# A change to a kernel

A Trainium2 kernel in raw Bass. Each change is traced through the code before it is run; then its result is given, and at the end why.

## The inputs

The reference program's inputs, by name, type and shape:

~~~text
x: float32 [32, 64, 256]
ctx_1024: float32 [32, 1601, 256]
L0_xattn_Wq: float32 [256, 256]
L0_xattn_Wk: float32 [256, 256]
L0_xattn_Wv: float32 [256, 256]
L0_attn_Wq: float32 [256, 64]
L0_attn_Wk: float32 [256, 64]
L0_attn_Wv: float32 [256, 256]
L0_ffn_w1: float32 [1024, 256]
L0_ffn_conv_w: float32 [1024, 1, 3]
L0_ffn_conv_b: float32 [1024]
L0_ffn_w2: float32 [256, 1024]
L1_xattn_W_kv: float32 [256, 512]
L1_xattn_W_q: float32 [256, 256]
L1_xattn_W_proj: float32 [256, 256]
L1_xattn_b_proj: float32 [256]
L1_attn_Wq: float32 [16, 16, 16]
L1_attn_Wk: float32 [16, 16, 16]
L1_attn_Wv: float32 [16, 16, 16]
L1_attn_W_O: float32 [256, 256]
L1_ffn_router_w: float32 [8, 256]
L1_ffn_gate_w: float32 [8, 1024, 256]
L1_ffn_up_w: float32 [8, 1024, 256]
L1_ffn_down_w: float32 [8, 256, 1024]
~~~

## The kernel

This version passes the check below. Parts that the changes do not touch are left out, as marked.

~~~python
from contextlib import ExitStack
import concourse.bass as bass
from concourse import mybir
ALU = mybir.AluOpType
ACT = mybir.ActivationFunctionType
F32 = mybir.dt.float32
F32R = mybir.dt.float32r
I32 = mybir.dt.int32
BF16 = mybir.dt.bfloat16
AX = mybir.AxisListType.X
P = 128
B, S, D = 32, 64, 256
NK = 1601
NKP = NK + 1
TILES = B * S // P
KT = D // P
KEY_TILES = -(-NK // P)
LAST_KEYS = NK - (KEY_TILES - 1) * P
HEADS, HD = 16, 16
PAIRS = HEADS // 2
HPT = P // HD
HID = 1024
HT = HID // P
EXPERTS = 8
CHUNK = 512
CHUNKS = B * S // CHUNK
TPC = CHUNK // P
BPC = CHUNK // S
UJ = HT // 2
UW = 2 * KT * UJ * P + UJ * D
UP_GATE = 2 * KT * UJ * P
SLOT_TILE = 256
SUBS = SLOT_TILE // P
SLOT_TILES = (2 * B * S - EXPERTS) // SLOT_TILE + EXPERTS
UNITS = 2 * SLOT_TILES
ROW = D + 4
RAWS = 3
TOKEN_BUFS = 3
VW = HD + 1
EPS = 1e-5
MASKED = -1e30
# ... lines 42 to 55 stand in the diff
HPQ = HEADS // QUARTERS
WEIGHTS = dict(sq=64, sk=64, sv=D, cq=D, hq=P, hk=P, hv=P, router=EXPERTS)
A_WEIGHTS = ("sq", "sk", "sv")
def at_head(h):
    return (2 * (h // 4 % 2) + h // 8) * 4 * S + h % 4 * S
def keys_of(t):
    return P if t < KEY_TILES - 1 else LAST_KEYS
class Tally:
    def __init__(self, **per):
        self.base, self.done, self.trip, self.per = 0, 0, None, per
        self.rate = 0
    def up(self, n=1):
        self.done += n
        return self.now()
    def now(self, less=0):
        fixed = self.base + self.done - less
        return fixed if self.trip is None else self.trip * self.rate + fixed
    def enter(self, phase, trip, first=0):
        self.rate = self.per.get(phase, 0)
        self.base, self.done, self.trip = self.base + self.done - first * self.rate, 0, trip
    def leave(self, phase, trips, first=0):
        assert self.done == self.rate, (phase, self.done, self.rate)
        self.base, self.done, self.trip = self.base + (first + trips) * self.rate, 0, None
def build(nc, io, out):
    ctx = ExitStack()
    with ctx:
        def sb(name, shape, dt=F32):
            return ctx.enter_context(nc.sbuf_tensor(name, shape, dt))
        def sem(name):
            return ctx.enter_context(nc.semaphore(name))
        x = sb("x", [P, TILES, D])
        ident = sb("ident", [P, P])
# ... lines 88 to 97 left out
        w = {n: sb("w_" + n, [P, KT, width]) for n, width in WEIGHTS.items() if n not in A_WEIGHTS}
# ... lines 99 to 105 left out
        cat = sb("cat", [P, D])
        attn_ch = sb("attn_ch", [P, KT, P])
        shift = sb("shift", [P, HEADS * S // 2], BF16)
        m8 = sb("m8", [P, 4, 32])
# ... lines 110 to 131 left out
        inc_et = sb_m("inc_et", [P, EXPERTS, TILES])
        place = sb_m("place", [P, TILES, EXPERTS])
        mask = sb_m("mask", [P, TILES, EXPERTS])
        slot_f = sb_m("slot_f", [P, 2, TILES])
        slot_i = sb_m("slot_i", [P, 2, TILES], I32)
        tile_no = sb_m("tile_no", [P, SLOT_TILES])
        past = sb_m("past", [P, EXPERTS + 1, SLOT_TILES])
        chosen = sb_m("chosen", [P, EXPERTS, SLOT_TILES])
        expert_f = sb_m("expert_f", [P, SLOT_TILES])
        expert_u = sb_m("expert_u", [P, SLOT_TILES], I32)
        tile_gate = sb_m("tile_gate", [P, SLOT_TILES])
        spans = sb_m("spans", [P, 3 * EXPERTS])
        rt = sb_m("rt", [P, 5 * TILES * EXPERTS])
        rsmall = sb_m("rsmall", [P, 56])
        moments_m = sb_m("moments_m", [P, TILES, 6])
        mv_m = sb_m("mv_m", [P, TILES, 2])
        rstd_m = sb_m("rstd_m", [P, 2, TILES])
        xnT_m = [sb_m(f"xnT_m{n}", [P, KT, P]) for n in range(TPC)]
        phase_m.close()
        phase_b, sb_b = scope()
        ctx_raw = sb_b("ctx_raw", [P, NKP])
        ctx_hi = sb_b("ctx_hi", [P, KT, NKP], F32R)
        ctx_lo = sb_b("ctx_lo", [P, KT, NKP], F32R)
        vals = sb_b("vals", [P, 2, KEY_TILES * HEADS * VW + HD])
        k_hi = sb_b("k_hi", [P, 2, KT, NKP], F32R)
        k_lo = sb_b("k_lo", [P, 2, KT, NKP], F32R)
        probs = sb_b("probs", [P, PROBS, HEADS * S])
        qbd_hi = sb_b("qbd_hi", [P, 2, KT, HPT * S], F32R)
        qbd_lo = sb_b("qbd_lo", [P, 2, KT, HPT * S], F32R)
        q_hi = sb_b("q_hi", [P, KT, P], F32R)
        q_lo = sb_b("q_lo", [P, KT, P])
# ... lines 163 to 169 stand in the diff
        attn4 = sb_b("attn4", [P, 4, P])
        phase_b.close()
        ctxT = sb("ctxT", [P, 2, KT * NKP])
        ctxN = sb("ctxN", [P, 2, KEY_TILES, D])
        work = sb("work", [P, 2, KT * NKP])
        hq_buf = sb("hq_buf", [P, 2048])
        identb = sb("identb", [P, P], BF16)
        big = sb("big", [P, 4096])
        w_a = {n: sb("w_" + n, [P, KT, width]) for n, width in WEIGHTS.items() if n in A_WEIGHTS}
        w.update(w_a)
        fold = sb("fold", [P, KT, D])
        vout = sb("vout", [P, KT, D])
        convw = sb("convw", [P, HT, 3])
        convb = sb("convb", [P, HT])
        w1q = sb("w1q", [P, KT, HID], BF16)
        w2q = sb("w2q", [P, HT, D], BF16)
        stat_s = sb("stat_s", [P, 6])
        mv_s = sb("mv_s", [P, 2])
        rstd_s = sb("rstd_s", [P, 2])
        moments_f = sb("moments_f", [P, TPC, 6])
        mv_f = sb("mv_f", [P, TPC, 2])
        rstd_f = sb("rstd_f", [P, 2, TPC])
        PS = ctx.enter_context(nc.psum_tensor("PS", [P, 8 * 512], F32))
        slots_d = nc.dram_tensor("slots_d", (SLOT_TILES * SLOT_TILE, ROW), F32).ap()
        sum_d = nc.dram_tensor("sum_d", (B * S + SLOT_TILE, D), F32).ap()
        def bank(n, width=512, rows=slice(0, P), at=0):
            return PS[rows, 512 * n + at:512 * n + at + width]
        ctxTv = ctxT[:, :, :].rearrange("p b (k n) -> p b k n", k=KT)
        ctxNf = ctxN[:, :, :, :].rearrange("p b t n -> p (b t n)")
        probsA = big[:, 0:NK]
        probsAT = big[:, 1664:1664 + KEY_TILES * P].rearrange("p (t q) -> p t q", q=P)
        qkT = big[:, 3328:3584].rearrange("p (k t) -> p k t", k=KT)
        att = cat[:, :]
# ... lines 203 to 229 left out
        def vals_of(n, t):
            all_of = vals[:, n, 0:KEY_TILES * HEADS * VW].rearrange("p (t h d) -> p t h d", h=HEADS, d=VW)
# ... lines 232 to 240 left out
        S_ = {n: sem(n) for n in """
# ... lines 242 to 244 left out
            qk_ps qk_ready scores_ps nmax_ready probsA_ready pT_ps pT_ready av_ps att_ready attT_ps attT_ready outA_ps x_done
# ... lines 246 to 248 left out
            wkv_hi_ready wkv_lo_ready ctx_hi_ready ctx_lo_ready proj_ps k_raw_ready k_hi_ready k_lo_ready v_ready mx_ps mx_red m8_ready m8T_ps shift_ready
            qB_ps qB_ready q_hi_ready q_lo_ready qbd_hi_ready qbd_lo_ready sc_ps pr_ready pv_done sums_ready den_ps cp_zero cp_in ones_ready attn_ready
            po_ps sqkv_ps sqkv_ready skbd_ready s4_ps s4_masked p4_ready p4T_ps p4T_ready o4_ps cat_ready wo_ps
# ... lines 252 to 275 left out
        def _(sp):
# ... lines 277 to 293 left out
            for h in range(HEADS):
                g, j = divmod(h, 4)
                sp.dma_start(w_cp4[32 * j:32 * j + HD, g, :], io["w_cp"][h % HPT * HD:h % HPT * HD + HD, h // HPT, :]).then_inc(s.cp_in, 16)
            for a in range(KT):
                if a:
                    sp.wait_ge(s.ctx_lo_ready, a * CTX_PARTS)
                sp.dma_start(ctx_raw[:, :], io["ctxT"][0, :, a * NKP:(a + 1) * NKP]).then_inc(s.ctxB_in, 16)
                if not a:
                    sp.wait_ge(s.x_done, XDONE_F)
                    sp.dma_start(wkv_raw, io["w_kv"]).then_inc(s.wkv_in, 16)
            sp.wait_ge(s.ids_ready, 4)
            for k in range(SUBS):
                sp.dma_start(slots_d.rearrange("(i s p) c -> s p i c", s=SUBS, p=P)[k],
                             pad_rows[:, k, None, :].broadcast_to([P, SLOT_TILES, ROW])).then_inc(s.pads_in, 16)
            with sp.Fori(1, B) as n:
                for a in range(KT):
                    sp.wait_ge(s.ctx_lo_ready, n * (KT * CTX_PARTS) + a * CTX_PARTS)
                    sp.dma_start(ctx_raw[:, :], io["ctxT"][bass.ds(n, 1), :, a * NKP:(a + 1) * NKP].rearrange("b p n -> (b p) n"))\
                      .then_inc(s.ctxB_in, 16)
            sp.wait_ge(s.x_done, XDONE_B)
# ... lines 314 to 343 left out
        def _(g):
# ... lines 345 to 354 left out
            g.memset(m8[:, :, :], 0.0).then_inc(s.consts_ready, 1)
# ... lines 356 to 388 left out
            def rsqrt_tiles(mv, rstd, tiles):
                g.wait_ge(s.ln_var, var.up(tiles))
                g.tensor_tensor(rstd[:, 0, :], mv[:, :, 1], eps[:, 0:1].broadcast_to([P, tiles]), ALU.add).then_inc(s.pool_step, 1)
                g.wait_ge(s.pool_step, step.up())
                g.tensor_tensor(rstd[:, 1, :], rstd[:, 0, :], neghalf[:, 0:1].broadcast_to([P, tiles]), ALU.pow).then_inc(s.ln_rstd, 1)
# ... lines 394 to 409 left out
            rows = Tally(F=2)
            with g.Fori(0, CHUNKS) as c:
                enter("F", c)
                hsc.enter("F", c)
                rows.enter("F", c)
# ... lines 415 to 422 left out
                g.wait_ge(s.rows_ready, rows.up(2))
# ... lines 424 to 429 left out
            scp = Tally(B=2 * KEY_TILES)
# ... lines 431 to 433 left out
            def split_keys(n):
                for p, (_, a, chunk) in enumerate(K_PIECES):
                    c, width = PROJ_CHUNKS[chunk]
                    g.wait_ge(s.k_hi_ready, kp.up())
                    g.tensor_tensor(k_lo[:, n, a, c:c + width], k_raw[p % 2][:, 0:width], k_hi[:, n, a, c:c + width].bitcast(F32),
                                    ALU.subtract).then_inc(s.k_lo_ready, 1)
            def split_ctx(part):
                a, half = divmod(part, CTX_PARTS)
                cols = slice(half * (NKP // CTX_PARTS), (half + 1) * (NKP // CTX_PARTS))
                g.wait_ge(s.ctx_hi_ready, ctp.up())
                g.tensor_tensor(ctx_lo[:, a, cols], ctx_raw[:, cols], ctx_hi[:, a, cols].bitcast(F32), ALU.subtract).then_inc(s.ctx_lo_ready, 1)
            def spread_queries(b):
                for to, part, done in ((qbd_hi, q_hi[:, :, :].bitcast(F32), s.qbd_hi_ready), (qbd_lo, q_lo[:, :, :], s.qbd_lo_ready)):
                    g.tensor_tensor(to[:, b, :, :].rearrange("p a (h q) -> p a h q", h=HPT),
                                    part[:, :, None, b * S:b * S + S].broadcast_to([P, KT, HPT, S]),
                                    head_of[:, None, :, None].broadcast_to([P, KT, HPT, S]), ALU.mult).then_inc(done, 1)
            def split_queries():
# ... lines 451 to 453 left out
                g.wait_ge(s.q_lo_ready, qb.now())
            def spread_keys(q):
                a, h = divmod(q * HPQ, HPT)
                if q >= 2:
                    g.wait_ge(s.s4_ps, s4p.up())
                g.tensor_tensor(skbd[q % 2], skT[:, a, None, :].broadcast_to([P, HPQ, P]),
                                head_of[:, h:h + HPQ, None].broadcast_to([P, HPQ, P]), ALU.mult).then_inc(s.skbd_ready, 1)
            def pool_pair(first, last):
                if not first:
                    g.wait_ge(s.sc_ps, scp.now())
# ... lines 464 to 480 left out
                if not last:
# ... lines 482 to 488 left out
                    g.wait_ge(s.sc_ps, scp.now() + KEY_TILES)
                    spread_queries(0)
                scp.up(2 * KEY_TILES)
# ... lines 492 to 495 left out
            for part in range(KT * CTX_PARTS):
                split_ctx(part)
            split_keys(0)
            for part in range(KT * CTX_PARTS):
                split_ctx(part)
# ... lines 501 to 543 left out
        def _(act):
            names = dict(xn_ps=dict(A=1, B=2, M=TPC), xs_ps=dict(A=1), qk_ps=dict(A=1), nmax=dict(A=1), attT=dict(A=1), qkv=dict(A=1),
                         snmax=dict(A=1), spT=dict(A=1),
                         xqT=dict(F=TPC), rows=dict(F=2), conv=dict(F=HT),
                         proj=dict(B=2 * len(PIECES)), sc=dict(B=2 * KEY_TILES), pv=dict(B=2),
# ... lines 549 to 572 left out
            def copy_qkv():
                act.wait_ge(s.qkv_ps, T["qkv"].up())
                act.copy(qk_s, bank(1, 256, slice(0, 64), 256)).then_inc(s.qkv_ready, 1)
# ... lines 576 to 583 left out
            def act_pair_a(first, last):
# ... lines 585 to 587 left out
                act.activation(probsA, PS[:, 2048:2048 + NK], ACT.Exp, bias=small[:, 1:2], scale=1 / 16,
# ... lines 589 to 612 left out
            with act.Fori(0, CHUNKS) as c:
# ... lines 614 to 618 left out
                act.wait_ge(s.rows_ps, T["rows"].up())
# ... lines 620 to 623 left out
                act.wait_ge(s.rows_ps, T["rows"].up())
                act.copy(rowscale, bank(5)).then_inc(s.rows_ready, 1)
            leave("F", CHUNKS)
            def evac(piece, n):
# ... lines 628 to 631 left out
                if kind == "k":
                    c, width = PROJ_CHUNKS[b]
                    p = pieces_evac[0] - 1
                    if p >= 2:
                        act.wait_ge(s.k_lo_ready, T["k_lo"].now() + p - 1)
                    act.copy(k_raw[p % 2][:, 0:width], bank(at, width)).then_inc(s.k_raw_ready, 1)
                    act.copy(k_hi[:, n, a, c:c + width], bank(at, width)).then_inc(s.k_hi_ready, 1)
                elif b - a == 2:
                    act.copy(vals_of(n, slice(a, b))[:, :, :, 0:HD], bank(at).rearrange("p (t h d) -> p t h d", h=HEADS, d=HD)).then_inc(s.v_ready, 1)
                else:
                    act.copy(vals_of(n, a)[0:LAST_KEYS, :, 0:HD], bank(at, D, slice(0, LAST_KEYS)).rearrange("p (h d) -> p h d", d=HD)).then_inc(s.v_ready, 1)
            def round_ctx(part):
                a, half = divmod(part, CTX_PARTS)
                cols = slice(half * (NKP // CTX_PARTS), (half + 1) * (NKP // CTX_PARTS))
                if half == 0:
# ... lines 647 to 677 left out
            def act_pair(first, last):
                for b in range(2):
# ... lines 680 to 688 left out
                    for t in range(KEY_TILES):
                        g = b * KEY_TILES + t
                        rows = slice(0, keys_of(t))
                        act.wait_ge(s.sc_ps, T["sc"].up())
                        act.activation(probs[rows, t % PROBS, :], PS[rows, 1024 * (t % 2):1024 * (t % 2) + 1024],
# ... lines 694 to 709 left out
            for part in range(KT * CTX_PARTS):
                round_ctx(part)
# ... lines 712 to 715 left out
            for part in range(KT * CTX_PARTS):
                round_ctx(part)
# ... lines 718 to 751 left out
            def round_hidden(m):
                u, pair = divmod(m, 2)
# ... lines 754 to 756 left out
                act.copy(h_hi[u % 2][:, 2 * pair:2 * pair + 2, :], hidden[m % 2][:, :, :]).then_inc(s.h_hi_ready, 1)
# ... lines 758 to 774 left out
        def _(pe):
            names = dict(xn=dict(A=1, B=2, M=TPC), xnT=dict(A=1, B=2, M=TPC), xs=dict(A=1), xsT=dict(A=1), qk=dict(A=1), probsA=dict(A=1), pT=dict(A=4),
                         att=dict(A=1), attT=dict(A=1), qkv=dict(A=2), sp=dict(A=1), spT=dict(A=1),
                         xq=dict(F=TPC), xqT=dict(F=TPC), diag=dict(F=2), h_scaled=dict(F=HT), hmax=dict(F=1), hq=dict(F=HT),
                         k_sb=dict(B=2 * len(K_PIECES)), v_sb=dict(B=2 * len(V_PIECES)), mx=dict(B=2 * MAX_UNITS), m8=dict(B=2), shift=dict(B=8),
                         qbd=dict(B=2), pr=dict(B=2 * KEY_TILES),
                         attn=dict(B=2), sums=dict(B=2), sqkv=dict(B=3), skbd=dict(B=QUARTERS), s4_masked=dict(B=QUARTERS), p4=dict(B=QUARTERS * HPQ), p4T=dict(B=QUARTERS),
                         cat=dict(B=QUARTERS), x_done=dict(A=2, F=TPC, B=3),
# ... lines 783 to 817 left out
            def project_s():
                pe.wait_ge(s.xsT_ready, T["xsT"].up())
                for n, m in enumerate(("sq", "sk")):
                    for k in range(KT):
                        pe.matmul(bank(1, P, slice(0, 64), 256 + n * P), w[m][:, k, :], xsT[:, k, :], start=k == 0, stop=k == KT - 1)
# ... lines 823 to 831 left out
            def weigh_s():
                pe.wait_ge(s.spT_ready, T["spT"].up())
                pe.matmul(bank(2, D, at=256), pT_s, v_s, start=True, stop=True).then_inc(s.so_ps, 1)
                T["x_done"].up()
            def pe_pair_a(first, last):
                pe.wait_ge(s.qk_ready, T["qk"].up())
                pe.wait_ge(s.ctxT_in, T["ctx"].up(16))
                for n, (c, width) in enumerate(KEY_CHUNKS):
                    for k in range(KT):
                        for b in range(2):
                            mm = pe.matmul(bank(4 + n, width, slice(b * S, b * S + S)), qkT[:, k, b * S:b * S + S],
                                           ctxTv[:, b, k, c:c + width], start=k == 0, stop=k == KT - 1)
# ... lines 844 to 848 left out
                for t in range(KEY_TILES):
                    to = (5, 6, 7, 0)[t // 4]
                    mm = pe.transpose(bank(to, P, slice(0, keys_of(t)), (t % 4) * P), probsA[:, t * P:t * P + keys_of(t)], ident[:, :])
                    if t % 4 == 3 or t == KEY_TILES - 1:
# ... lines 853 to 855 left out
                pe.wait_ge(s.ctxN_in, T["ctx"].now())
                for t in range(KEY_TILES):
                    if t % 4 == 0:
                        pe.wait_ge(s.pT_ready, T["pT"].up())
                    rows = slice(0, keys_of(t))
                    for b in range(2):
                        mm = pe.matmul(bank(4, D, slice(b * S, b * S + S)), probsAT[rows, t, b * S:b * S + S], ctxN[rows, b, t, :],
                                       start=t == 0, stop=t == KEY_TILES - 1)
# ... lines 864 to 880 left out
                T["x_done"].up()
# ... lines 882 to 897 left out
            with pe.Fori(0, CHUNKS) as c:
# ... lines 899 to 927 left out
                for k in range(TPC):
                    if k >= 2:
                        pe.wait_ge(s.x_done, T["x_done"].up())
                    for j in range(HT):
                        mm = pe.matmul(bank(6 + k % 2, D), hq[:, j, k * P:k * P + P], w2q[:, j, :], start=j == 0, stop=j == HT - 1)
                    mm.then_inc(s.o_ps, 1)
                T["x_done"].up(2)
            leave("F", CHUNKS)
            count = [0]
            def project(piece, n):
                kind, a, b = piece
                at = 6 - count[0] % 2
                count[0] += 1
                p = count[0] - 1
                if p >= 2 and p - 2 < len(K_PIECES):
                    pe.wait_ge(s.k_hi_ready, T["k_sb"].now() + p - 1)
                elif p >= 2:
                    pe.wait_ge(s.v_ready, T["v_sb"].now() + p - 1 - len(K_PIECES))
                if kind == "k":
                    c, width = PROJ_CHUNKS[b]
                    cols = slice(a * P, a * P + P)
                    for k in range(KT):
                        pe.matmul(bank(at, width), wkv_hi[:, k, cols], ctx_hi[:, k, c:c + width], start=k == 0, stop=False)
                        pe.matmul(bank(at, width), wkv_hi[:, k, cols], ctx_lo[:, k, c:c + width], start=False, stop=False)
                        mm = pe.matmul(bank(at, width), wkv_lo[:, k, cols], ctx_hi[:, k, c:c + width], start=False, stop=k == KT - 1)
                else:
                    for t in range(a, b):
                        rows = slice(0, keys_of(t))
                        keys = slice(t * P, t * P + keys_of(t))
                        to = bank(at, D, rows, (t - a) * D)
                        for k in range(KT):
                            pe.matmul(to, ctx_hi[:, k, keys], wkv_hi[:, k, D:2 * D], start=k == 0, stop=False)
                            pe.matmul(to, ctx_hi[:, k, keys], wkv_lo[:, k, D:2 * D], start=False, stop=False)
# ... lines 961 to 974 stand in the diff
                pe.wait_ge(s.pr_ready, T["pr"].up())
                for g in range(4):
                    for j in range(4):
                        h = 4 * g + j
                        mine = (t * HEADS + h) * VW
                        mm = pe.matmul(bank(4, S, slice(32 * j, 32 * j + 32), g * S), vals[rows, n, mine:mine + 32],
                                       probs[rows, t % PROBS, at_head(h):at_head(h) + S],
                                       start=t == 0 and g == 0, stop=t == KEY_TILES - 1, skip_group_check=True)
                if t == KEY_TILES - 1:
                    mm.then_inc(s.pv_done, 1)
            def end_batch(n, fin):
                pe.wait_ge(s.sums_ready, T["sums"].up())
                if n == 0 and fin:
                    pe.wait_ge(s.p4T_ready, T["p4T"].now() + 1)
                pe.matmul(bank(7, D), spread[:, :, :].rearrange("p j d -> p (j d)"), sums_sb[:, :], start=True, stop=True).then_inc(s.den_ps, 1)
            def finish(g):
                if g == 0:
                    pe.wait_ge(s.attn_ready, T["attn"].up(2))
                    pe.wait_ge(s.cp_in, 16 * HEADS)
                    for k in range(4):
                        mm = pe.matmul(bank(7, D), attn4[:, k, :], w_cp4[:, k, :], start=k == 0, stop=k == 3)
                    mm.then_inc(s.po_ps, 1)
                if g == 2:
                    transpose_xn(7)
                if g == 3:
                    pe.wait_ge(s.v_ready, T["v_sb"].now())
                    pe.wait_ge(s.xnT_ready, T["xnT"].up())
                    for n, m in enumerate(("hq", "hk")):
                        for a in range(KT):
                            pe.matmul(bank(7, P, at=(2 * n + a) * P), w[m][:, a, :], xnT[:, a, :], start=True, stop=True)
                    for a in range(KT):
                        mm = pe.matmul(bank(6, P, at=a * P), xnT[:, a, :], w["hv"][:, a, :], start=True, stop=True)
                    mm.then_inc(s.sqkv_ps, 1)
                if g in (4, 6, 8, 10):
                    q = (g - 4) // 2
                    if q == 0:
                        pe.wait_ge(s.k_lo_ready, T["k_sb"].now())
# ... lines 1012 to 1023 left out
                if g in (7, 9, 11, 13):
                    q = (g - 7) // 2
                    if q:
                        pe.wait_ge(s.cat_ready, T["cat"].up())
                    if q in (0, 3):
                        pe.wait_ge(s.v_ready, T["v_sb"].now())
                    pe.wait_ge(s.p4T_ready, T["p4T"].up())
                    for k in range(HPQ):
                        mm = pe.matmul(bank(5, HD, at=k * HD), p4T[:, k, :], v4[:, (q * HPQ + k) * HD:(q * HPQ + k + 1) * HD], start=True, stop=True)
                    mm.then_inc(s.o4_ps, 1)
                if g == 15:
                    T["s4_masked"].up()
                    pe.wait_ge(s.cat_ready, T["cat"].up())
                    pe.matmul(bank(7, 1), ones[:, :], ones[:, 0:1], start=True, stop=True)
                    catv = cat[:, :].rearrange("p (i r) -> p r i", r=4)
                    for r in range(4):
                        for b in range(2):
                            rows = slice(b * S, b * S + S)
                            mm = pe.matmul(bank(5 + b, D, rows), catv[rows, r, :], wo[rows, r, :], start=r == 0, stop=r == 3)
                    mm.then_inc(s.wo_ps, 1)
                    T["x_done"].up(3)
            def prepare(g):
                if g == 19:
                    transpose_xn(7)
                if g == 20:
                    pe.wait_ge(s.xnT_ready, T["xnT"].up())
                    for o in range(KT):
                        for k in range(KT):
                            mm = pe.matmul(bank(7, P, at=o * P), w["cq"][:, k, o * P:o * P + P], xnT[:, k, :], start=k == 0, stop=k == KT - 1)
                    mm.then_inc(s.qB_ps, 1)
            def pe_batch(n, first, last):
                ahead = not (last and n == 1)
                pieces = list(PIECES) if ahead else []
                count[0] = 0
                pe.wait_ge(s.k_lo_ready, T["k_sb"].now())
                pe.wait_ge(s.qbd_hi_ready, T["qbd"].up())
# ... lines 1060 to 1077 stand in the diff
                for piece in pieces:
                    project(piece, 1 - n)
                if ahead:
                    T["k_sb"].up(len(K_PIECES))
                    T["v_sb"].up(len(V_PIECES))
                pe.wait_ge(s.shift_ready, T["shift"].up(4))
                for t in range(KEY_TILES):
                    rows = slice(0, keys_of(t))
                    keys = slice(t * P, t * P + keys_of(t))
                    halves = [(r, slice(64 * r, 64 * r + 64)) for r in range(2)]
                    for r, part in halves:
                        pe.matmul(bank(2 * (t % 2) + r, 512, rows), onesb[part, rows], shift[part, :], start=True, stop=False, skip_group_check=True)
                    for a in range(KT):
                        for keys_part, queries in ((k_hi, qbd_hi), (k_hi, qbd_lo), (k_lo, qbd_hi)):
                            for r, part in halves:
                                mm = pe.matmul(bank(2 * (t % 2) + r, 256, rows, a * 256), keys_part[part, n, a, keys],
                                               queries[part, n, a, r * 256:r * 256 + 256], start=False, stop=keys_part is k_lo, skip_group_check=True)
                    mm.then_inc(s.sc_ps, 1)
                    if t >= 1:
                        weigh(n, t - 1)
                    if not first:
                        finish(n * KEY_TILES + t)
                    if not last:
                        prepare(n * KEY_TILES + t)
            def pe_pair(first, last):
                for n in range(2):
                    pe_batch(n, first, last)
            pe.wait_ge(s.x_done, XDONE_F)
            prepare(19)
            prepare(20)
            count[0] = 0
            pe.wait_ge(s.wkv_lo_ready, 1)
            pe.wait_ge(s.ctx_lo_ready, T["ctxB"].up(KT * CTX_PARTS))
            for piece in PIECES:
                project(piece, 0)
# ... lines 1113 to 1120 left out
            weigh(1, KEY_TILES - 1)
            end_batch(1, True)
# ... lines 1123 to 1148 left out
            def up_and_gate(u):
                gate_hi, up_hi, _ = unit_parts(unit_hi[u % 2])
                gate_lo, up_lo, _ = unit_parts(unit_lo[u % 2])
# ... lines 1152 to 1155 left out
                for pair in range(2):
                    m = 2 * u + pair
                    if m >= 2:
                        pe.wait_ge(s.hidden_ready, m - 1)
                    for at, hi, lo, done in ((m % 2, gate_hi, gate_lo, s.g_ps), (2 + m % 2, up_hi, up_lo, s.u_ps)):
                        for j in range(2):
                            to = bank(at, SLOT_TILE, at=j * SLOT_TILE)
                            for k in range(KT):
                                cols = slice((2 * pair + j) * P, (2 * pair + j) * P + P)
# ... lines 1165 to 1168 left out
            def down(u):
                _, _, out_hi = unit_parts(unit_hi[u % 2])
                _, _, out_lo = unit_parts(unit_lo[u % 2])
                i, half = divmod(u, 2)
                pe.wait_ge(s.h_lo_ready, 2 * (u + 1))
                pe.wait_ge(s.down_lo, u + 1)
                for n in range(SUBS):
                    if not half and i:
                        pe.wait_ge(s.eo_ready, (i - 1) * SUBS + n + 1)
                    cols = slice(n * P, n * P + P)
                    for j in range(UJ):
                        pe.matmul(bank(4 + n, D), h_hi[u % 2][:, j, cols], out_hi[:, j, :], start=j == 0 and half == 0, stop=False)
                        pe.matmul(bank(4 + n, D), h_hi[u % 2][:, j, cols], out_lo[:, j, :], start=False, stop=False)
                        mm = pe.matmul(bank(4 + n, D), h_lo[u % 2][:, j, cols], out_hi[:, j, :], start=False, stop=j == UJ - 1 and half == 1)
# ... lines 1183 to 1192 left out
        def _(v):
            names = dict(step=dict(A=7, F=43, B=21),
                         rstd=dict(A=2, F=1, B=2), scores=dict(A=1), pT=dict(A=4), probsA=dict(A=1), av=dict(A=1), outA=dict(A=1),
                         ss=dict(A=1), sp=dict(A=1), so=dict(A=1), x_done=dict(A=2, F=TPC, B=3),
                         rows=dict(F=2), h_ps=dict(F=HT), mid=dict(F=HT), silu=dict(F=HT), hmaxT=dict(F=1), o=dict(F=TPC), odd=dict(F=HT // 2),
                         mx=dict(B=2 * MAX_UNITS), m8T=dict(B=2), den=dict(B=2),
# ... lines 1199 to 1243 left out
            for n, r in enumerate((w1_raw, w2_raw)):
                v.tensor_reduce(small[:, 86 + n:87 + n], r, AX, ALU.add, apply_absolute_value=True).then_inc(s.vec_step, 1)
# ... lines 1246 to 1262 left out
            def norm_s(xi):
                v.wait_ge(s.x_done, T["x_done"].now())
# ... lines 1265 to 1267 left out
            def mask_s():
# ... lines 1269 to 1271 left out
                v.tensor_reduce(small[:, 4:5], s_s, AX, ALU.max).then_inc(s.vec_step, 1)
                v.wait_ge(s.vec_step, own())
                v.tensor_scalar(small[:, 5:6], small[:, 4:5], -1 / 8, None, ALU.mult).then_inc(s.snmax_ready, 1)
            def add_s(xi):
# ... lines 1276 to 1279 left out
                v.scalar_tensor_tensor(xi, bank(2, D, at=256), small[:, 7:8], xi, ALU.mult, ALU.add).then_inc(s.x_done, 1)
                T["x_done"].up()
            def vec_pair_a(before, xi, after):
# ... lines 1283 to 1285 left out
                v.tensor_reduce(small[:, 0:1], PS[:, 2048:2048 + NK], AX, ALU.max).then_inc(s.vec_step, 1)
# ... lines 1287 to 1290 left out
                for q in range(4):
# ... lines 1292 to 1294 left out
                    else:
                        v.tensor_copy(probsAT[0:LAST_KEYS, 12, :], bank(0, P, slice(0, LAST_KEYS))).then_inc(s.pT_ready, 1)
# ... lines 1297 to 1306 left out
                v.tensor_tensor(xi, bank(3, D, at=256), xi, ALU.add).then_inc(s.x_done, 1)
                T["x_done"].up()
# ... lines 1309 to 1318 left out
            v.wait_ge(s.x_done, XDONE_A)
# ... lines 1320 to 1322 left out
            with v.Fori(0, CHUNKS) as c:
# ... lines 1324 to 1329 left out
                for k in range(TPC):
                    v.wait_ge(s.vec_step, own())
                    v.tensor_reduce(small[:, k:k + 1], xn_f[k], AX, ALU.max, apply_absolute_value=True).then_inc(s.vec_step, 1)
# ... lines 1333 to 1347 left out
                v.wait_ge(s.rows_ready, T["rows"].up())
# ... lines 1349 to 1356 left out
                v.tensor_reduce(hmax, hs.rearrange("p j t -> p t j"), AX, ALU.max, apply_absolute_value=True).then_inc(s.hmax_ready, 1)
                v.wait_ge(s.hmaxT_ps, T["hmaxT"].up())
                v.tensor_reduce(small[:, 16:20], bank(4).rearrange("p (k t) -> p k t", k=TPC), AX, ALU.max).then_inc(s.vec_step, 1)
                v.wait_ge(s.vec_step, own())
                v.tensor_scalar(small[:, 20:24], small[:, 16:20], 1e-5, None, ALU.max).then_inc(s.vec_step, 1)
                v.wait_ge(s.vec_step, own())
                v.reciprocal(small[:, 24:28], small[:, 20:24]).then_inc(s.vec_step, 1)
                v.wait_ge(s.vec_step, own())
                v.tensor_scalar(small[:, 28:32], small[:, 24:28], 127.0, None, ALU.mult).then_inc(s.vec_step, 1)
                v.tensor_scalar(small[:, 32:36], small[:, 20:24], small[:, 85:86], None, ALU.mult).then_inc(s.vec_step, 1)
                v.wait_ge(s.vec_step, T["step"].up(2))
                diagonals(28)
                v.wait_ge(s.rows_ready, T["rows"].up())
                for j in range(HT):
                    if j % 2:
                        v.wait_ge(s.odd_scaled, T["odd"].up())
                    else:
                        v.tensor_tensor(hs[:, j, :], hs[:, j, :], rowscale, ALU.mult).then_inc(s.vec_step, 1)
                        v.wait_ge(s.vec_step, own())
                    v.tensor_scalar(hq[:, j, :], hs[:, j, :], MAGIC, MAGIC, ALU.add, ALU.subtract).then_inc(s.hq_ready, 1)
                for k in range(TPC):
                    xk = x[:, bass.ds(c * TPC + k, 1), :].rearrange("p a n -> p (a n)")
                    v.wait_ge(s.o_ps, T["o"].up())
                    v.scalar_tensor_tensor(xk, bank(6 + k % 2, D), small[:, 32 + k:33 + k], xk, ALU.mult, ALU.add).then_inc(s.x_done, 1)
                T["x_done"].up(TPC)
                v.wait_ge(s.x_done, T["x_done"].now())
            leave("F", CHUNKS)
            def end_batch(b):
                v.wait_ge(s.den_ps, T["den"].up())
                v.reciprocal(inv_sb[:, :], bank(7, D)).then_inc(s.vec_step, 1)
                v.wait_ge(s.vec_step, own())
                v.tensor_tensor(attn4[:, :, b * S:b * S + S], sums_sb[:, :].rearrange("p (g q) -> p g q", g=4),
# ... lines 1389 to 1403 stand in the diff
                v.scalar_tensor_tensor(sh8[:, 1, :], bank(2, P), -1.0, sh8[:, 0, :], ALU.mult, ALU.subtract)\
                 .then_inc(s.vec_step, 1)
                v.wait_ge(s.vec_step, own())
                for r in range(2):
                    for part in range(2):
                        rows = slice(64 * r + 32 * part, 64 * r + 32 * part + PAIRS)
                        for a in range(KT):
                            mine = slice(rows.start + 4 * a + 2 * r, rows.start + 4 * a + 2 * r + 2)
                            ins = v.tensor_tensor(shift[rows, a * 256:a * 256 + 256].rearrange("p (h q) -> p h q", h=2),
                                                  sh8[rows, part, None, :].broadcast_to([PAIRS, 2, P]),
                                                  ident[rows, mine, None].broadcast_to([PAIRS, 2, P]), ALU.mult)
                        ins.then_inc(s.shift_ready, 1)
            def finish(g, xi):
                if g == 0:
                    v.wait_ge(s.po_ps, T["po"].up())
                    v.tensor_tensor(xi, bank(7, D), xi, ALU.add).then_inc(s.vec_step, 1)
                    v.wait_ge(s.vec_step, own())
                    v.tensor_tensor(xi, xi, bias_p[:, :], ALU.add).then_inc(s.x_done, 1)
                    v.wait_ge(s.x_done, T["x_done"].up())
                    v.tensor_copy(carrier_v[:, :], eps[:, :])
                    moments(xi)
                if g == 1:
                    normalize(xi).then_inc(s.xn_ready, 1)
                if g in (4, 6, 8, 10):
                    q = (g - 4) // 2
                    if q >= 2:
                        v.wait_ge(s.p4T_ps, T["p4T"].up())
                    v.wait_ge(s.s4_ps, T["s4"].up())
                    v.tensor_tensor(s4[q % 2], bank(6).rearrange("p (h t) -> p h t", h=HPQ),
                                    causal[:, None, :].broadcast_to([P, HPQ, P]), ALU.add).then_inc(s.vec_step, 1)
                    v.wait_ge(s.vec_step, own())
                    v.tensor_reduce(s4_max, s4[q % 2], AX, ALU.max).then_inc(s.vec_step, 1)
                    v.wait_ge(s.vec_step, own())
                    v.tensor_scalar(s4_nmax[q % 2], s4_max, -(HD ** -0.5), None, ALU.mult).then_inc(s.s4_masked, 1)
                if g in (7, 9, 11, 13):
# ... lines 1439 to 1443 left out
                    v.tensor_tensor(cat[:, q * HPQ * HD:(q + 1) * HPQ * HD].rearrange("p (h e) -> p h e", h=HPQ),
                                    bank(5, HPQ * HD).rearrange("p (h e) -> p h e", h=HPQ),
                                    s4_inv[q % 2][:, :, None].broadcast_to([P, HPQ, HD]), ALU.mult).then_inc(s.cat_ready, 1)
                if g == 15:
                    T["p4T"].up(2)
                    v.wait_ge(s.wo_ps, T["wo"].up())
                    for b in range(2):
                        rows = slice(b * S, b * S + S)
                        v.tensor_tensor(xi[rows, :], bank(5 + b, D, rows), xi[rows, :], ALU.add).then_inc(s.x_done, 1)
                    T["x_done"].up(2)
# ... lines 1454 to 1458 left out
            def vec_pair(before, after):
                for b in range(2):
                    maxima(b, before is None)
                    for t in range(KEY_TILES):
                        if before is not None:
                            finish(b * KEY_TILES + t, before)
                        if after is not None:
                            prepare(b * KEY_TILES + t, after)
# ... lines 1467 to 1477 left out
            end_batch(1)
            for g in range(16):
                finish(g, x[:, TILES - 1, :])
            v.wait_ge(s.x_done, XDONE_B)
# ... lines 1482 to 1493 left out
            def wide(a):
                return a[:, :, None].broadcast_to([P, TILES, EXPERTS])
            ranks = rank[:, None, :].broadcast_to([P, TILES, EXPERTS])
            v.tensor_reduce(rows16(0), logits, AX, ALU.max).then_inc(s.vec_step, 1)
# ... lines 1498 to 1500 left out
            def first_of_largest(p, largest, hot):
                v.tensor_reduce(largest, p, AX, ALU.max).then_inc(s.vec_step, 1)
# ... lines 1503 to 1507 left out
                v.tensor_reduce(rows16(32), rc, AX, ALU.max).then_inc(s.vec_step, 1)
# ... lines 1509 to 1528 left out
            v.tensor_reduce(rsmall[:, 0:EXPERTS], rc.rearrange("p t e -> p e t"), AX, ALU.add).then_inc(s.vec_step, 1)
            v.tensor_reduce(rsmall[:, EXPERTS:2 * EXPERTS], mask[:, :, :].rearrange("p t e -> p e t"), AX, ALU.add).then_inc(s.vec_step, 1)
# ... lines 1531 to 1549 left out
            v.tensor_tensor(past[:, 1:EXPERTS, :], ends[:, 0:EXPERTS - 1, None].broadcast_to([P, EXPERTS - 1, SLOT_TILES]),
                            tile_no[:, None, :].broadcast_to([P, EXPERTS - 1, SLOT_TILES]), ALU.is_le).then_inc(s.vec_step, 1)
            v.wait_ge(s.vec_step, T["step"].up(2))
            v.tensor_scalar(base, base, float(SLOT_TILE), None, ALU.mult).then_inc(s.vec_step, 1)
            v.tensor_reduce(expert_f[:, :], past[:, 1:EXPERTS, :].rearrange("p e i -> p i e"), AX, ALU.add).then_inc(s.vec_step, 1)
            v.wait_ge(s.vec_step, T["step"].up(2))
            v.tensor_scalar(expert_u[:, :], expert_f[:, :], 2.0, None, ALU.mult).then_inc(s.experts_ready, 1)
            v.tensor_tensor(tot_et[:, :, :], tot_et[:, :, :], base[:, :, None].broadcast_to([P, EXPERTS, TILES]), ALU.add).then_inc(s.vec_step, 1)
# ... lines 1558 to 1564 left out
            v.tensor_reduce(slot_f[:, 0, :], rc, AX, ALU.add).then_inc(s.vec_step, 1)
            v.tensor_reduce(slot_f[:, 1, :], rp, AX, ALU.add).then_inc(s.vec_step, 1)
# ... lines 1567 to 1576 left out
            v.tensor_tensor(chosen[:, :, :], chosen[:, :, :], rsmall[:, 32:40, None].broadcast_to([P, EXPERTS, SLOT_TILES]), ALU.mult).then_inc(s.vec_step, 1)
            v.wait_ge(s.vec_step, own())
            v.tensor_reduce(tile_gate[:, :], chosen[:, :, :].rearrange("p e i -> p i e"), AX, ALU.add).then_inc(s.gates_ready, 1)
# ... lines 1580 to 1591 left out
            def rest_of_hidden(m):
                u, pair = divmod(m, 2)
                v.wait_ge(s.h_hi_ready, m + 1)
                v.tensor_tensor(h_lo[u % 2][:, 2 * pair:2 * pair + 2, :], hidden[m % 2][:, :, :],
                                h_hi[u % 2][:, 2 * pair:2 * pair + 2, :].bitcast(F32), ALU.subtract).then_inc(s.h_lo_ready, 1)
# ... lines 1597 to 1627 left out
def kernel(**inputs):
# ... lines 1629 to 1633 left out
    def rows(m):
# ... lines 1635 to 1642 left out
    ctxT = np.zeros((B, P, KT, NKP), ctx.dtype)
    ctxT[:, :, :, :NK] = ctx.transpose(0, 2, 1).reshape(B, KT, P, NK).transpose(0, 2, 1, 3)
    ctxN = np.zeros((B, KEY_TILES * P, D), ctx.dtype)
    ctxN[:, :NK] = ctx
    ctxN = ctxN.reshape(B, KEY_TILES, P, D).transpose(0, 2, 1, 3)
    def unit(e, half):
        mine = slice(half * HID // 2, (half + 1) * HID // 2)
        three = a["L1_ffn_gate_w"][e, mine].T, a["L1_ffn_up_w"][e, mine].T, a["L1_ffn_down_w"][e, :, mine].T
        return np.concatenate([rows(m).reshape(P, -1) for m in three], axis=1)
    wo = a["L1_attn_W_O"].reshape(4, 64, D).transpose(1, 0, 2)
    arrays = {
        "x": a["x"].reshape(TILES, P, D).transpose(1, 0, 2),
        "ctxT": ctxT.reshape(B, P, KT * NKP),
        "ctxN": ctxN.reshape(B, P, KEY_TILES * D),
        "w_xqT": rows(a["L0_xattn_Wq"].T), "w_xkT": rows(a["L0_xattn_Wk"].T), "w_xv": rows(a["L0_xattn_Wv"]),
        "w_sq": rows(a["L0_attn_Wq"]), "w_sk": rows(a["L0_attn_Wk"]), "w_sv": rows(a["L0_attn_Wv"]),
        "w1T": rows(a["L0_ffn_w1"].T).reshape(P, -1), "w2T": rows(a["L0_ffn_w2"].T).reshape(P, -1),
        "conv_w": rows(a["L0_ffn_conv_w"].reshape(HID, 3)), "conv_b": a["L0_ffn_conv_b"].reshape(HT, P).T,
        "w_kv": rows(a["L1_xattn_W_kv"]).reshape(P, -1), "w_cq": rows(a["L1_xattn_W_q"]), "w_cp": rows(a["L1_xattn_W_proj"]),
        "b_p": np.broadcast_to(a["L1_xattn_b_proj"], (P, D)),
        "w_hq": by_head(a["L1_attn_Wq"]), "w_hk": by_head(a["L1_attn_Wk"]), "w_hv": by_head(a["L1_attn_Wv"]),
        "w_o": np.concatenate([wo, wo]),
        "w_router": rows(a["L1_ffn_router_w"].T),
        "experts": np.stack([unit(e, half) for e in range(EXPERTS) for half in range(2)]),
# ... lines 1667 to 1676 left out
~~~

## The check

Each version is built for the chip and then run in the instruction-level simulator with its race detector on. The run must end, and the outputs must be finite and agree with the reference within bounds. A version can fail by a data race, a semaphore race, a deadlock, NaN or inf, wrong values, a read of memory that it has not written, or a refusal by the build. The simulator fills memory that was never written with NaN and refuses most reads of bytes that still belong to an earlier tile.

## Change 1, to the kernel above

~~~diff
--- before.py
+++ after.py
@@ -42,14 +42,13 @@
 MAGIC = 12582912.0
 KEY_CHUNKS = [(c, min(512, NK - c)) for c in range(0, NK, 512)]
 HALF = NKP // 2 + NKP // 2 % 2
-MAX_CHUNKS = [(0, 512), (512, HALF - 512), (HALF, 512), (HALF + 512, NKP - HALF - 512)]
 PROJ_CHUNKS = [(0, HALF - 400), (HALF - 400, 400), (HALF, 400), (HALF + 400, NKP - HALF - 400)]
 CTX_PARTS = 2
-MAX_UNITS = 2 * PAIRS
+MAX_UNITS = 8
 K_PIECES = [("k", o, c) for o in range(KT) for c in range(len(PROJ_CHUNKS))]
 V_PIECES = [("v", t, min(t + 2, KEY_TILES)) for t in range(0, KEY_TILES, 2)]
 PIECES = K_PIECES + V_PIECES
-PIECE_AFTER = (0, 2, 3, 4, 5, 7, 9, 10, 12, 13, 15)
+PIECES_AFTER = (1, 1, 1, 2, 1, 2, 1, 1)
 CTX_STEPS = (1, 2, 6, 7)
 PROBS = 3
 QUARTERS = 4
@@ -163,7 +162,7 @@
         wkv_hi = sb_b("wkv_hi", [P, KT, 2 * D], F32R)
         wkv_lo = sb_b("wkv_lo", [P, KT, 2 * D], F32R)
         sideB = sb_b("sideB", [P, 3584])
-        mpart = sb_b("mpart", [P, PAIRS, 2])
+        mpart = sb_b("mpart", [P, PAIRS, 4])
         sh8 = sb_b("sh8", [P, 2, P], BF16)
         sums_sb = sb_b("sums", [P, D])
         inv_sb = sb_b("inv", [P, D])
@@ -961,14 +960,13 @@
                             mm = pe.matmul(to, ctx_lo[:, k, keys], wkv_hi[:, k, D:2 * D], start=False, stop=k == KT - 1)
                 mm.then_inc(s.proj_ps, 1)
             def maxima(n, u):
-                pair, half = divmod(u, 2)
-                if u >= 2:
-                    pe.wait_ge(s.mx_red, T["mx"].now() + u - 1)
-                for c, width in MAX_CHUNKS[2 * half:2 * half + 2]:
-                    at = 1024 * ((u + 1) % 2) + c - HALF * half
-                    at = PS[:, at:at + width]
-                    mm = pe.matmul(at, qbd_hi[:, n, pair // 4, (pair % 4) * P:(pair % 4) * P + P], k_hi[:, n, pair // 4, c:c + width],
-                                   start=True, stop=True)
+                a, part = divmod(u, 4)
+                if u:
+                    pe.wait_ge(s.mx_red, T["mx"].now() + u)
+                c, width = PROJ_CHUNKS[part]
+                for j in range(4):
+                    rows = slice(32 * j, 32 * j + 32)
+                    mm = pe.matmul(bank(j, width), qbd_hi[rows, n, a, j * P:j * P + P], k_hi[rows, n, a, c:c + width], start=True, stop=True)
                 mm.then_inc(s.mx_ps, 1)
             def weigh(n, t):
                 rows = slice(0, keys_of(t))
@@ -1060,18 +1058,18 @@
                 pe.wait_ge(s.qbd_lo_ready, T["qbd"].now())
                 if ahead:
                     pe.wait_ge(s.ctx_lo_ready, T["ctxB"].up(KT * CTX_PARTS))
+                if ahead:
+                    project(pieces.pop(0), 1 - n)
+                if not (first and n == 0):
+                    weigh(1 - n, KEY_TILES - 1)
                 for u in range(MAX_UNITS):
                     maxima(n, u)
-                    if not (first and n == 0):
-                        if u == 0:
-                            weigh(1 - n, KEY_TILES - 1)
-                        if u == 2:
-                            end_batch(1 - n, not first)
-                    if ahead and u in PIECE_AFTER:
-                        project(pieces.pop(0), 1 - n)
+                    if u == 1 and not (first and n == 0):
+                        end_batch(1 - n, not first)
+                    if ahead:
+                        for _ in range(PIECES_AFTER[u]):
+                            project(pieces.pop(0), 1 - n)
                 T["mx"].up(MAX_UNITS)
-                if ahead:
-                    project(pieces.pop(0), 1 - n)
                 pe.wait_ge(s.m8_ready, T["m8"].up())
                 pe.matmul(bank(2, 1, at=511), ones[:, :], ones[:, 0:1], start=True, stop=True)
                 pe.transpose(bank(2, P), m8[:, :, :].rearrange("p c x -> p (c x)"), ident[:, :]).then_inc(s.m8T_ps, 1)
@@ -1389,15 +1387,15 @@
                                 inv_sb[:, :].rearrange("p (g q) -> p g q", g=4), ALU.mult).then_inc(s.attn_ready, 1)
             def maxima(b, first):
                 for u in range(MAX_UNITS):
-                    pair, half = divmod(u, 2)
-                    width = HALF if half == 0 else NK - HALF
-                    at = 1024 * ((u + 1) % 2)
+                    a, part = divmod(u, 4)
+                    width = min(PROJ_CHUNKS[part][1], NK - PROJ_CHUNKS[part][0])
                     v.wait_ge(s.mx_ps, T["mx"].up())
-                    v.tensor_reduce(mpart[:, pair, half:half + 1], PS[:, at:at + width], AX, ALU.max).then_inc(s.mx_red, 1)
-                    if u == 2 and not (first and b == 0):
+                    v.tensor_reduce(mpart[:, 4 * a:4 * a + 4, part], PS[:, 0:2048].rearrange("p (j x) -> p j x", j=4)[:, :, 0:width],
+                                    AX, ALU.max).then_inc(s.mx_red, 1)
+                    if u == 1 and not (first and b == 0):
                         end_batch(1 - b)
                 v.wait_ge(s.mx_red, T["mx"].now())
-                v.tensor_reduce(m8[:, :, 0:PAIRS], mpart[:, None, :, :].broadcast_to([P, 4, PAIRS, 2]), AX, ALU.max).then_inc(s.m8_ready, 1)
+                v.tensor_reduce(m8[:, :, 0:PAIRS], mpart[:, None, :, :].broadcast_to([P, 4, PAIRS, 4]), AX, ALU.max).then_inc(s.m8_ready, 1)
                 v.wait_ge(s.m8T_ps, T["m8T"].up())
                 v.tensor_scalar(sh8[:, 0, :], bank(2, P), -1.0, None, ALU.mult).then_inc(s.vec_step, 1)
                 v.wait_ge(s.vec_step, own())
~~~

### Trace

1. The hunks in order.
 - Constants: `MAX_CHUNKS` goes, `MAX_UNITS` becomes 8, `PIECES_AFTER` replaces `PIECE_AFTER`.
 - `mpart` grows from `[P, PAIRS, 2]` to `[P, PAIRS, 4]`.
 - PE `maxima`: each unit is four 32-row matmuls into banks 0 to 3, over one `PROJ_CHUNKS` piece; it waits on `mx_red` from u=1.
 - PE `pe_batch`: piece 0 and `weigh(1 - n, 12)` come before unit 0, `end_batch` comes after unit 1, and pieces follow every unit.
 - Vector `maxima`: one reduce over four banks per unit, `end_batch` at u=1, and an `m8` reduce over 4 parts.

2. Shapes and indices. NKP=1602 gives HALF=802, so `PROJ_CHUNKS` is (0,402), (402,400), (802,400), (1202,400). These cover 1602 columns, each at most 512 fp32, so each fits a bank. The reduce widths are 402, 400, 400 and min(400, 1601-1202)=399, so the padding column is left out. Parts 0 to 3 for a=0 and a=1 fill `mpart[:, 0:4, part]` and `mpart[:, 4:8, part]`. All 32 values per partition are written before the `m8` reduce.

3. Does a 32-row contraction lose anything? Head h of a tile lies on partitions 16h to 16h+15 and columns 64h to 64h+63, because `spread_queries` multiplies by `head_of`. Columns `j*P:j*P+P` hold heads 2j and 2j+1, whose nonzero partitions are 32j to 32j+31. The slice `rows` is exactly these. The pair number 4a+j agrees with the old `pair // 4` and `pair % 4`. The values agree up to rounding.

4. Are the operands legal? Both start at partition 32j, one of 0, 32, 64, 96, which the Trainium skill on TensorE allows as row tile positions. The PSUM page warns that different row tiles must not write one bank at the same time. Here row tile j always has bank j. Unit u+1 waits for the reduce of unit u, and the scores (64-row tiles) come after `m8_ready`. The vector operand has one PSUM input of shape [P,4,width] and writes 4 SBUF values. The `m8` input `[P, 4, PAIRS, 4]` reduces to `[P,4,8]`. No fault here.

5. Semaphore counts. The `mx` rate is 2*8=16 in both PE and Vector tables, and each batch adds 8. PE unit 1 waits for now+1, unit 4 for now+4, unit 7 for now+7. Vector makes one `mx_red` per unit, 8 per batch. Its final wait is at its full count after eight `up()`. No mismatch.

6. Can unit 0 overwrite scores still being read? The previous batch leaves tile 11 in banks 2,3 and tile 12 in banks 0,1. `weigh(1 - n, KEY_TILES - 1)` now precedes unit 0, and its `pe.wait_ge(s.pr_ready, T["pr"].up())` waits for the Exp of tile 12. The earlier Exp is on the same FIFO engine. For the first batch there is no previous score, and `pe.wait_ge(s.x_done, XDONE_F)` stands before phase B. The `m8T` read of bank 2 precedes `shift_ready`, hence the scores. Closed.

7. Pieces. 8 K and 7 V pieces make 15. One goes in front, 1+1+1+2+1+2+1+1=10 inside, and `for piece in pieces` takes the last 4. Piece 0 lets ScalarE rewrite `k_hi[:, 1-n]`, whose last readers, the scores of tile 12, were issued earlier on PE. `vals[:, 1-n]` is rewritten from piece 8 on, after `weigh`. Nothing is overtaken.

8. Could the moved `end_batch` deadlock? PE reaches it after unit 1. It needs `sums_ready`, which follows `pv_done` from the weigh already issued. The former order needed `sums_ready` before piece 1, so the sums step cannot lie behind a later evacuation. Vector increments `mx_red` for unit 1 before waiting on `den_ps`; PE gives `den_ps` before unit 2. In bank 7, unit 1's wait for now+1 precedes the write, the same strength as the old unit 2's now+1. No cycle.

9. Projection banks. `at = 6 - count[0] % 2`: piece 0 uses bank 6, piece 1 bank 5, with no wait for p<2. Who used those banks last? In a pair after the first, with n=0, the s4 products use bank 6 at g=4,6,8,10, and o4 uses bank 5 at g=7,9,11. In batch n=1 piece 0 writes bank 6; its last vector read is at g=10, followed by `s4_masked`. The p4 transposes that follow are in omitted lines, but `end_batch`'s `T["p4T"].now() + 1` implies q=3's were issued by then. Piece 0's place relative to the maxima waits was also unprotected before (old unit 0 had no wait). Only the `pr_ready` wait moved behind it, and its chain runs through ScalarE.

10. Bank 5 and piece 1 at n=1. At g=11 (n=0, t=11, q=2) PE writes `bank(5, HD, at=k * HD)` and increments `o4_ps`. Vector then reads `bank(5, HPQ * HD)` into `cat` and increments `cat_ready`. PE next waits for that `cat_ready` at g=13, which is n=1, t=0: after all the pieces of batch n=1.
 What formerly kept piece 1 behind this read? Old piece 1 came after u=2, and old `maxima(n, 2)` waited `mx_red` for now+1. Vector reduces unit 0 of batch 1 only after `finish(11)` and `finish(12)`, in FIFO order, so that wait covered the bank 5 read.
 Now `PIECES_AFTER[0]` is 1: piece 1 is issued right after `maxima(n, 0)`, and `if u:` skips the wait at u=0. The first `mx_red` wait is in unit 1, after piece 1's matmuls.

11. Does another wait cover it? Between g=11 and piece 1 PE waits on:
 - `pr_ready` for tiles 11 and 12, from ScalarE's Exp, released by `sc_ps`;
 - `k_lo_ready`, `qbd_hi_ready`, `qbd_lo_ready` and `ctx_lo_ready`, all from GpSimd;
 - the p4 transposes of q=3, which rest on `s4_masked` from g=10, one step before the g=11 read.
 The weigh's `shift_ready` and `mx` chains of batch 0 are older than g=11. `cat_ready` counts 4 per pair on PE: g=9, 11, 13 and 15. None is waited in this window in the printed lines. Parts of the ScalarE and GpSimd streams are omitted, so an indirect order there cannot be excluded, but none is printed.

12. Other transitions. From n=1 to n=0 the last bank 5 and 6 reads are the `wo` adds at g=15. `prepare(20)` waits on `xnT_ready`, behind a normalize that Vector issues after `finish(15)`, so that direction is ordered. The first pair has no `finish`, so the exposure starts with the pairs that have `before`. Within a batch, p>=2 waits on the evacuation two pieces earlier.

13. Weighing. The algebra, chunks, counts and score banks 0 to 3 hold. The fault is the early piece 1: in batch n=1 its matmuls into bank 5 have no visible wait behind Vector's read of the q=2 attention output in bank 5. The PSUM page calls for guarding by bank and quadrant. Timing would usually let the short read finish, so the values may be right, but a detector that asks for an ordering should report the two accesses. The forecast is a data race on PSUM bank 5; the remaining doubt lies in the omitted ScalarE and GpSimd lines.

Verdict before the run: it fails with a data race (chance of passing: 32 in 100).

### Result

The version failed with a data race.

~~~text
PsumBankConflict: PSUM bank conflict (core 0): PE WRITE(PS) and the earlier DVE READ(PS) both use PSUM bank 5, partitions 0-31, and nothing orders them: the earlier instruction is DVE instruction #810 and engine PE is only synchronized with DVE instructions through #808.
Prior Instruction I-12377 : DVE TensorTensor wait:S[o4_ps]>=R[DVE_tmp_12337] out=[dt.float32@cat_set+128:[[256, 128], [1, 64]]] in=[dt.float32@PS_set+2560:[[4096, 128], [1, 64]], dt.float32@small_set+60:[[96, 128], [1, 4], [0, 16]]] op=AluOpType.mult  update:S[cat_ready]++1
Current Instruction I-5899 :  PE Matmult out=[dt.float32@PS_set+2560:[[4096, 128], [1, 400]]] in=[dt.float32r@ctx_hi_set+402:[[3204, 128], [1, 400]], dt.float32r@wkv_hi_set:[[1024, 128], [1, 128]]] start_tensor_calc=True stop_tensor_calc=False tile_size=(128, 128) tile_position=(0, 0) 
~~~

## Trying a fix

Step 10 found this. DVE's read at `PS_set+2560` into `cat_set+128` is q=2 at g=11. PE's 400-column write from `ctx_hi_set+402` is piece 1. DVE #810 is unordered, since PE knows only through #808. Piece 1 must follow unit 1's `mx_red` wait.

~~~diff
--- before.py
+++ after.py
@@ -49,5 +49,5 @@
 V_PIECES = [("v", t, min(t + 2, KEY_TILES)) for t in range(0, KEY_TILES, 2)]
 PIECES = K_PIECES + V_PIECES
-PIECES_AFTER = (1, 1, 1, 2, 1, 2, 1, 1)
+PIECES_AFTER = (0, 2, 1, 2, 1, 2, 1, 1)
 CTX_STEPS = (1, 2, 6, 7)
 PROBS = 3
~~~

Unit 1 waits for the `mx_red` that DVE gives after `finish(11)` and `finish(12)`, so piece 1 in bank 5 follows that read. The tuple still sums to 10, leaving four pieces, and bank parity stays. `end_batch` again precedes piece 1, as in the passing kernel, so the order against ScalarE should hold. Piece 0 in bank 6 still precedes `weigh`; its ordering rests on omitted p4 lines. A fault in a later pair could have been hidden. Chance of passing: 84 in 100.

The patched version passed the check.

The patched version passed; it was not run on a chip. The patch cures the fault: piece 1 now follows unit 1's `mx_red` wait. It gives up projecting between units 0 and 1, also in batches with no exposed read. With the tuple kept, a wait for `T["cat"].now() + 1` before piece 1, in batch n=1 of the pairs after the first, would also name the read. In the first pair no `finish` gives `cat_ready`, so that wait would deadlock there. Piece 0 in bank 6, left in place, raised no report; the try's account of it rests on left-out lines.

## Why change 1 failed

The deciding rule is in the Trainium skill's PSUM page: two engines on one bank and quadrant need an order. Before the change, unit 2's `mx_red` wait came before piece 1 and supplied it through Vector's FIFO. That page says overlapping accesses raise an error and colliding reads mostly get wrong data, so a chip is exposed too; whether the timing overlaps there was not run.

The trace in hindsight. The forecast was right, and steps 10 and 11 decided it.

One detail is false. Step 11 speaks of "The weigh's `shift_ready`", but `weigh` waits on `pr_ready`; `shift_ready` is waited in `pe_batch` before the scores. The conclusion is unaffected.

The result settles step 11's doubt that omitted ScalarE or GpSimd lines might order the pair: they do not. Step 9 on the p4 transposes and step 12 on `normalize` after `finish(15)` rested partly on left-out lines. The patched version leaves piece 0 ahead of every `mx_red` wait of its batch and passed, so the check found bank 6 ordered at both places. It moves piece 1 in every batch, so the pass does not test step 12's order for bank 5 without that wait.

To carry over. When work writing a shared PSUM bank is moved earlier past a semaphore wait, list the last accesses of each bank by other engines in the preceding phase, reads and writes alike, and find the wait that still orders them. A wait for an unrelated reduce may have been covering such an access through the other engine's FIFO.
